# A change to a kernel

A Trainium2 kernel in raw Bass for eight cores. Each change is traced through the code before it is run; then its result is given, and at the end why.

## The inputs

From the reference program:

~~~python
kernel_name = 'mk_rec_standalone_d1_rec_r8_442ca6'
~~~

The reference program's inputs, by name, type and shape, before any split over the cores:

~~~text
r_input_ids: int32 [2048, 64]
L0_rec_item_emb: float32 [25001, 64]
L0_rec_pos_emb: float32 [64, 64]
L0_rec_ln1_g: float32 [2, 64]
L0_rec_ln1_b: float32 [2, 64]
L0_rec_Wq: float32 [2, 64, 64]
L0_rec_bq: float32 [2, 64]
L0_rec_Wk: float32 [2, 64, 64]
L0_rec_bk: float32 [2, 64]
L0_rec_Wv: float32 [2, 64, 64]
L0_rec_bv: float32 [2, 64]
L0_rec_ln2_g: float32 [2, 64]
L0_rec_ln2_b: float32 [2, 64]
L0_rec_W1: float32 [2, 64, 64]
L0_rec_b1: float32 [2, 64]
L0_rec_W2: float32 [2, 64, 64]
L0_rec_b2: float32 [2, 64]
L0_rec_lnf_g: float32 [64]
L0_rec_lnf_b: float32 [64]
L0_rec_out_item_emb: float32 [25000, 64]
~~~

## The kernel

This version passes the check below. Parts that the changes do not touch are left out, as marked.

~~~python
from contextlib import ExitStack
import concourse.bass as bass
from concourse import mybir
F32 = mybir.dt.float32
BF16 = mybir.dt.bfloat16
I32 = mybir.dt.int32
ALU = mybir.AluOpType
ACT = mybir.ActivationFunctionType
AX = mybir.AxisListType.X
P = 128
CORES = 8
LANES = 4
WIDE = 2
TILES = 8
PAIRS = TILES // 2
# ... lines 16 to 24 left out
    def at(self, n, *name):
        return n * self.per_pass + self.index[name]
    def start(self, n):
        return n * self.per_pass
def each(*names):
    return [(name, v) for name in names for v in range(WIDE)]
# ... lines 31 to 33 left out
def recommender(nc, ids, item_emb, pos_emb, wqT, wkT, wv, w1, w2, cols, rows, out_emb, const, out):
    B, S = ids.shape
    NI, D = item_emb.shape
# ... lines 37 to 40 left out
    PASSES = B // BATCH
# ... lines 42 to 50 left out
    SBUFS = 7
    SEQS = LANES * PASSES
    PER = 1
# ... lines 54 to 59 left out
    ROUNDS = [(k, e) for k in range(RAW_LOADS) for e in range(2) if e == 0 or (k + 1) * CHUNK <= NO]
    assert NO % WINDOW in (0, WINDOW // 2) and (NO % CHUNK) % (2 * EL) == 0 and (NO % CHUNK) // (2 * EL) <= P
    ctx = ExitStack()
    with ctx:
        def sem(name):
            return ctx.enter_context(nc.semaphore(name))
# ... lines 66 to 71 left out
        def sb(name, shape, dt=F32):
            return ph1.enter_context(nc.sbuf_tensor("s_" + name, shape, dt))
        ident = sb("ident", [P, P])
        maskid = sb("maskid", [P, P], BF16)
        ones_b = sb("ones_b", [P, P], BF16)
        later = sb("later", [P, 512], BF16)
        ksel = sb("ksel", [P, 512], BF16)
# ... lines 79 to 82 left out
        bd = {k: sb("bd_" + k, [P, P]) for k in ("m", "w1", "w2", "w1b", "w2b")}
        bdv = sb("bdv", [P, P])
        bdg = sb("bdg", [P, 2])
# ... lines 86 to 94 left out
        bv3 = sb("bv3", [P, PAIRS * P], BF16)
        gsum = sb("gsum", [P, 2])
        idx_all = sb("idx_all", [P, T], I32)
        kept_all = sb("kept_all", [P, T])
        last_i = sb("last_i", [P, PASSES], I32)
        last_all = sb("last_all", [P, PASSES])
        LN = range(LANES)
        GR = range(LANES // WIDE)
        work = sb("work", [P, 14, 512])
        def slot(i):
            return work[:, i, :]
        def tiles(i):
            return work[:, i, :].rearrange("p (t f) -> p t f", f=D)
        tokens = sb("tokens", [P, SEQS, TILES, D])
        def SEQ(n, u):
            return tokens[:, n * LANES + u]
        G = [slot(v) for v in range(WIDE)]
# ... lines 112 to 120 stand in the diff
        def S2N(u, n):
            spare = u < WIDE and n % 2
            return (S2Nb[:, u, :] if spare else S2[:, LANES + u, :]).rearrange("p (t f) -> p t f", f=D)
        cstage = S2[:, 0:5, :].rearrange("p a f -> p (a f)")
        idf, idn = S2[:, 5, 0:P], S2[:, 5, P:2 * P]
        ids_in = S2[:, 5, 2 * P:3 * P].bitcast(I32)
        wq_d = S2[0:D, 6, 0:256].rearrange("p (l f) -> p l f", l=2)
# ... lines 128 to 132 left out
        cenE, zmE = ends[:, 0:D], ends[:, D:2 * D]
        hatE = ends[:, P:2 * P]
        finE = ends[:, 2 * P:3 * P]
        yTE, hTE, zE = (ends[0:D, i * P:(i + 1) * P] for i in (3, 4, 5))
        ebn = sb("ebn", [P, 6])
        es = {k: sb("es_" + k, [P, 1]) for k in ("sum", "diff", "m2", "rho", "tmp", "rstd")}
        bn = sb("bn", [P, LANES, 2, TILES, 6])
# ... lines 140 to 146 stand in the diff
        last_now = sb("last_now", [P, 1])
        kept_now = sb("kept_now", [P, LANES * TILES])
        rbn = sb("rbn", [P, 6])
        rs = {k: sb("rs_" + k, [P, 1]) for k in
              ("sum", "diff", "m2", "rho", "tmp", "rstd", "mean",
               "qsum", "qm", "max", "negmax", "den", "rden", "ra", "rb")}
        rhat = sb("rhat", [P, D])
        Q2 = sb("Q2", [P, D])
        rT = sb("rT", [D, P])
        G2B = sb("G2B", [P, LANES, 32])
        idrow = work[:, 10:14, :].rearrange("p n f -> p (n f)").bitcast(I32)
# ... lines 158 to 160 left out
        P2T = sb("P2T", [P, PAIRS, P])
# ... lines 162 to 164 left out
        pl = [ph1.enter_context(nc.psum_tensor(f"pl{u}", [P, 512], F32)) for u in LN]
# ... lines 166 to 184 left out
        const_set = sem("const_set")
        gathered = [[sem(f"gathered{h}_{i}") for i in range(TILES // PER)] for h in range(2)]
# ... lines 187 to 193 left out
        dve_g = [sem(f"dve_g{g}") for g in GR]
        act_g = [sem(f"act_g{g}") for g in GR]
        pe_g = [sem(f"pe_g{g}") for g in GR]
        dve_row = sem("dve_row")
        act_row = sem("act_row")
        pe_row = sem("pe_row")
        dve_steps = (each("cen1", "hat1") + [("qs",), ("qsr",), ("qtok",)] + [("qrow", k) for k in range(4)]
                     + [(name, v) for v in range(WIDE) for name in ("max", "shift")]
# ... lines 202 to 208 stand in the diff
        DL = [Steps(dve_g[g], dve_steps) for g in GR]
        AL = [Steps(act_g[g], act_steps) for g in GR]
        PL = [Steps(pe_g[g], pe_steps) for g in GR]
        DR = Steps(dve_row, [("now",), ("kept",), ("xlm",), ("abn",)] + norm_steps("_a")
                   + [("mean",), ("hat",), ("gain",), ("q",), ("qsum",), ("qm",), ("g2",), ("flag2",),
                      ("max",), ("negmax",), ("rden",), ("ra",), ("rb",)] + [("p2T", k) for k in range(PAIRS)]
                   + [("a2a",), ("a2",), ("x2a",), ("x2",)])
        AR = Steps(act_row, [("qT",), ("exp",), ("a2T",)])
# ... lines 217 to 223 left out
        AE = Steps(act_end, [("yT",), ("hT",), ("fin",)])
        PE = Steps(pe_end, [("yT",), ("h",), ("o",), ("z",), ("fin",)])
        product = sem("product")
        banks = [po[0], po[1], pl[0], pl[1], pl[2], pl[3]]
# ... lines 228 to 234 left out
            used[2 * pair] += 1
            used[2 * pair + 1] += 1
            home.append((2 * pair, used[2 * pair]))
        first_two = next(i for i in range(STORES) if home[i][0] == 2)
        first_three = next(i for i in range(STORES) if home[i][0] == 4)
        ids_tiles = ids.rearrange("b s -> (b s)").rearrange("(q r p) -> r q p", r=TR, p=P)
        ids_rows = ids.rearrange("b s -> (b s)").rearrange("(c x a p) -> c a x p", x=PAIRS, a=2, p=P)
# ... lines 242 to 248 stand in the diff
        LOADS = 20 + 2 * LANES
        CW = [("ident", ident), ("maskid", maskid), ("later", later), ("ksel", ksel), ("rsel", rsel), ("other", other),
              ("abrow", abrow), ("ab01", ab01)]
        SET_ACT = 5
        SET_IDX, SET_KEPT = 8, 9
        SET_DVE = SET_KEPT + 2 + 3 + 7 + 3 + 2
        FILL_FIRST = 4
        def setup_sp(sp):
            sp.dma_start(ids_in[0:TR], ids_tiles[:, 0], allow_slow_non_contiguous=True).then_inc(ids_loaded, 16)
            sp.dma_start(fill_row[:], item_emb[NI - 1:NI].broadcast_to([P, D])).then_inc(fill_in, 16)
            sp.dma_start(pos[0:S, :], pos_emb).then_inc(pos_in[0], 16)
            sp.dma_start(pos[S:P, :], pos_emb).then_inc(pos_in[1], 16)
# ... lines 261 to 264 left out
            into = [(t[h * D:(h + 1) * D, h * D:(h + 1) * D], w) for t, w in
                    ((bdv, wv[0]), (bd["w1"], w1[0]), (bd["w2"], w2[0]), (bd["w1b"], w1[1]), (bd["w2b"], w2[1])) for h in range(2)]
# ... lines 267 to 278 left out
            for n in range(PASSES):
                for u in LN:
                    sp.dma_start(idrow[32 * u + 16:32 * u + 18, n * 512:(n + 1) * 512].rearrange("a (x p) -> a x p", p=P),
                                 ids_rows[n * LANES + u]).then_inc(ids_in_rows, 16)
# ... lines 283 to 303 left out
        def table_act(act, rounds):
            for r in rounds:
# ... lines 306 to 309 left out
                nc.scalar.activation(embT[:, at:at + n * items // 2].rearrange("q (p a) -> q p a", a=items // 2)[:, :, EL * e:EL * e + EL],
                                     po[r % 2][:, :].rearrange("q (a p) -> q p a", a=EL)[:, 0:n, :], ACT.Copy).then_inc(emb_put, 1)
                if e == 1 and load + RAWS < RAW_LOADS:
                    load_raw(act, load + RAWS)
        def setup_act(act):
            act.dma_start(ident[:], const[:, 0:P]).then_inc(ident_in, 16)
            act.dma_start(cstage[:, 0:const.shape[1]], const[:, :]).then_inc(const_in, 16)
            act.wait_ge(set_pe, 2 + 4)
            nc.scalar.activation(bd["m"][0:D, 0:D], pr[0:D, 0:D], ACT.Copy, scale=0.125).then_inc(set_act, 1)
            nc.scalar.activation(bd["m"][D:P, D:P], pr[D:P, 0:D], ACT.Copy, scale=0.125).then_inc(set_act, 1)
            nc.scalar.activation(m2dup[:, 0:D], pr[0:D, 64:128], ACT.Copy, scale=0.125).then_inc(set_act, 1)
            nc.scalar.activation(m2dup[:, D:P], pr[0:D, 64:128], ACT.Copy, scale=0.125).then_inc(set_act, 1)
            nc.scalar.activation(cbias[:, :], pr[:, 128:130], ACT.Copy, scale=0.125).then_inc(set_act, 1)
        def setup_pool(pool):
# ... lines 324 to 327 left out
            for ab in range(2):
                for u in LN:
                    nc.gpsimd.memset(G2B[ab * D:ab * D + D, u, 16 + ab:17 + ab], 1.0).then_inc(cleared, 1)
# ... lines 331 to 334 left out
        def setup_pe(pe):
            pe.wait_ge(set_dve, 7)
            pe.wait_ge(ident_in, 16)
            nc.tensor.transpose(pl[0][:, 0:TR], idf[0:TR], ident[0:TR, 0:TR]).then_inc(set_pe, 1)
            nc.tensor.transpose(pl[1][:, 0:TR], idn[0:TR], ident[0:TR, 0:TR]).then_inc(set_pe, 1)
# ... lines 340 to 344 left out
        def setup_dve(dve):
# ... lines 346 to 354 left out
            done(nc.vector.tensor_tensor(idn[0:TR], idn[0:TR], idf[0:TR], ALU.add))
# ... lines 356 to 358 left out
            done(nc.vector.tensor_scalar(idn[0:TR], idn[0:TR], float(MASK_ID), None, ALU.not_equal))
            assert k[0] == SET_IDX - 1
            dve.wait_ge(fill_in, 16)
            def fill(q):
                nc.vector.tensor_copy(tokens[:, q], fill_row[:].unsqueeze(1).broadcast_to([P, TILES, D])).then_inc(filled, 1)
            for q in range(FILL_FIRST):
                fill(q)
            dve.wait_ge(set_pe, 2)
            done(nc.vector.tensor_copy(idx_all[:, 0:TR], pl[0][:, 0:TR]))
            done(nc.vector.tensor_copy(kept_all[:, 0:TR], pl[1][:, 0:TR]))
            assert k[0] == SET_KEPT
            for q in range(FILL_FIRST, SEQS):
                fill(q)
            def constants():
# ... lines 373 to 380 stand in the diff
                if step == 0:
                    dve.wait_ge(loaded, 16 * LOADS)
                    dve.wait_ge(cleared, CLEARED_ALL)
                    done(nc.vector.tensor_copy(last_all[:], last_i[:]))
                elif step == 1:
                    done(nc.vector.tensor_scalar(last_all[:], last_all[:], float(MASK_ID), None, ALU.not_equal))
                elif step == 2:
                    done(nc.vector.tensor_reduce(gsum[:, 0:1], row0[:, 0, :], AX, ALU.add))
                elif step == 3:
                    done(nc.vector.tensor_reduce(gsum[:, 1:2], row0[:, 1, :], AX, ALU.add))
                elif step == 4:
                    done(nc.vector.tensor_scalar(gsum[:, 0:1], gsum[:, 0:1], -0.5, None, ALU.mult))
                elif step == 5:
                    done(nc.vector.tensor_copy(bvb[:, 0, :], bv))
                elif step == 6:
                    done(nc.vector.tensor_copy(bvt[:, 0, :], bvb[:, 0, :]))
                elif step == 7:
# ... lines 398 to 404 left out
                elif step == 11:
                    done(nc.vector.tensor_copy(bvb[:, 2, :], bvt[:, 3, :]))
                else:
                    part = step - 12
                    for x in range(PAIRS):
                        m = nc.vector.tensor_copy(bv3[32 * part:32 * part + 1, x * P:x * P + P].rearrange("p (t f) -> p t f", f=D),
# ... lines 411 to 413 left out
            done(nc.vector.tensor_copy(dupI[0:D, :], ident[0:D, 0:D]))
            done(nc.vector.tensor_copy(dupI[D:P, :], ident[D:P, D:P]))
            for step in range(15):
                weights(step)
            dve.wait_ge(ids_in_rows, 16 * LANES * PASSES)
            nc.vector.tensor_scalar(idflag[:].rearrange("p n f -> p (n f)"), idrow, float(MASK_ID), None, ALU.is_equal).then_inc(idflag_made, 1)
            assert k[0] == SET_DVE
        def all_set(engine):
# ... lines 422 to 428 stand in the diff
            engine.wait_ge(seq_made, (n * LANES + u + 1) * (TILES // PER))
        def flat(tile, lo=0, hi=512):
            return tile.rearrange("p t f -> p (t f)")[:, lo:hi] if len(tile.shape) == 3 else tile[:, lo:hi]
        def turn(bank, tile, pairs=PAIRS):
            for x in range(pairs):
                m = nc.tensor.transpose(bank[:, x * P:(x + 1) * P], flat(tile, x * P, (x + 1) * P), ident[:])
            return m
        def end_pe(pe, c, step):
            if step == "yT":
                pe.wait_ge(dve_end, DE.at(c, "hatb"))
                m = nc.tensor.transpose(pr[0:D, 0:P], cenE, ident[:])
            elif step == "h":
                pe.wait_ge(act_end, AE.at(c, "yT"))
                m = nc.tensor.matmul(pr[0:D, 0:P], bd["w1b"][0:D, 0:D], yTE, start=True, stop=True)
            elif step == "o":
                pe.wait_ge(act_end, AE.at(c, "hT"))
                m = nc.tensor.matmul(pr[0:D, 0:P], bd["w2b"][0:D, 0:D], hTE, start=True, stop=True)
# ... lines 446 to 452 left out
        def end_act(act, c, step):
            act.wait_ge(pe_end, PE.at(c, {"hT": "h"}.get(step, step)))
# ... lines 455 to 475 left out
        def end_dve(dve, c, step):
# ... lines 477 to 479 left out
            elif step == "z":
                dve.wait_ge(pe_end, PE.at(c, "o"))
                nc.vector.scalar_tensor_tensor(out=zE, in0=pr[0:D, 0:P], scalar=col[0:D, 11:12], in1=yTE,
                                               op0=ALU.add, op1=ALU.add).then_inc(dve_end, 1)
# ... lines 484 to 488 left out
            else:
                dve.wait_ge(act_end, AE.at(c, "fin"))
                nc.vector.tensor_copy(hid[:, c * BATCH:(c + 1) * BATCH].rearrange("p (u t s) -> p u s t", u=LANES, s=2),
                                      finE.rearrange("p (u s t) -> p u s t", u=LANES, t=TILES)[:, :, 0:2, :]).then_inc(dve_end, 1)
# ... lines 493 to 495 left out
        def multiply(pe, items):
            for k in items:
                c, at, w = window(k)
                b, use = home[k]
                if k % ITEMS == 0:
                    pe.wait_ge(dve_end, DE.at(c, "hid"))
                    pe.wait_ge(emb_put, len(ROUNDS))
                if k == first_two:
                    pe.wait_ge(act_g[0], AL[0].at(LAST, "s2N", WIDE - 1))
                if k == first_three:
                    pe.wait_ge(act_g[1], AL[1].at(LAST, "s2N", WIDE - 1))
                if use > 1:
                    pe.wait_ge(left[b], use - 1)
                    pe.wait_ge(left[b + 1], use - 1)
                for half in range(2):
                    for odd in range(2):
                        h = slice(odd * D, odd * D + D)
                        m = nc.tensor.matmul(banks[b + odd][half * BATCH:half * BATCH + BATCH, 0:w], hid[h, c * BATCH:(c + 1) * BATCH],
                                             embT[h, at // 2 + half * w:at // 2 + half * w + w], start=True, stop=True, skip_group_check=True)
                        if half == 1:
                            m.then_inc(product, 1)
        def leave(engine, items, odds=range(2)):
            for k in items:
                c, at, w = window(k)
                b, use = home[k]
                if k >= SBUFS:
                    engine.wait_ge(stored[k % SBUFS], 32 * (k // SBUFS))
                for odd in odds:
                    engine.wait_ge(product, 2 * k + odd + 1)
                    to = outs[k % SBUFS][:, 0:2 * w].rearrange("p (n h) -> p n h", h=2)[:, :, odd]
# ... lines 526 to 530 left out
        def half_pe(pe, first=None, second=None, rows=None, done=None, end=None, slices={}, table=((), ())):
            def point(name):
                return slices.get(name, ())
            if first is not None:
                g, n = first
                lanes = [(v, g * WIDE + v) for v in range(WIDE)]
            if second is not None:
                g2, n2 = second
                lanes2 = [(v, g2 * WIDE + v) for v in range(WIDE)]
            if second is not None:
                for v, u in lanes2:
                    pe.wait_ge(dve_g[g2], DL[g2].at(n2, "prob", v))
                    turn(pl[u], XN[u]).then_inc(pe_g[g2], 1)
            if first is not None:
                for v, u in lanes:
                    if not (isinstance(n, int) and n == 0):
                        pe.wait_ge(act_g[g], AL[g].start(n))
                    sequence_made(pe, n, u)
                    turn(pl[u], SEQ(n, u)).then_inc(pe_g[g], 1)
            if rows is not None:
                for gg in GR:
                    pe.wait_ge(dve_g[gg], DL[gg].at(rows, "last", 1))
                if first is not None:
                    pe.wait_ge(dve_g[1 - g], DL[1 - g].at(n, "qs"))
# ... lines 555 to 558 left out
            multiply(pe, point("a"))
            if done is not None:
                pe.wait_ge(dve_row, DR.at(done, "p2T", PAIRS - 1))
                for u in LN:
                    for x in range(PAIRS):
                        m = nc.tensor.matmul(pr[32 * u:32 * u + 32, 0:P], P2T[:, x, 32 * u:32 * u + 32],
                                             S2N(u, done)[:, 2 * x:2 * x + 2, :].rearrange("p t f -> p (t f)"),
                                             start=(x == 0), stop=(x == PAIRS - 1), skip_group_check=True)
                m.then_inc(pe_row, 1)
            if end is not None:
# ... lines 569 to 581 stand in the diff
                    pe.wait_ge(dve_g[g], DL[g].at(n, "hat1", v))
                    turn(pl[u], XN[u]).then_inc(pe_g[g], 1)
                pe.wait_ge(dve_z[g], DZ[g].at(n, "kflag"))
                if rows is not None:
                    pe.wait_ge(dve_row, DR.at(rows, "xlm"))
                elif g == 1:
                    pe.wait_ge(dve_g[0], DL[0].at(n, "qs"))
                elif n > 0:
                    pe.wait_ge(dve_g[1], DL[1].at(n - 1, "qs"))
                if done is not None:
                    pe.wait_ge(dve_row, DR.at(done, "g2"))
                nc.tensor.transpose(pm[:, 0:P], kflag[g][:].rearrange("p u t -> p (u t)"), ident[:]).then_inc(pe_g[g], 1)
            if done is not None:
                pe.wait_ge(dve_row, DR.at(done, "a2"))
                nc.tensor.transpose(pr[0:D, 0:P], A2[:], ident[:]).then_inc(pe_row, 1)
# ... lines 597 to 603 stand in the diff
                    pe.wait_ge(act_g[g], AL[g].at(n, "qT", v))
                    nc.tensor.matmul(pl[u][:], bd["m"][:], QT[u][:], start=True, stop=True).then_inc(pe_g[g], 1)
            if done is not None:
# ... lines 607 to 612 stand in the diff
                for x in range(PAIRS):
                    m = nc.tensor.matmul(pl[u][:, x * P:(x + 1) * P], KT[u][:, x * P:(x + 1) * P], bdv[:],
                                         start=False, stop=(x == PAIRS - 1), skip_group_check=True)
                m.then_inc(pe_g[g], 1)
            def query_sums():
                pe.wait_ge(act_g[g], AL[g].at(n, "kflagT"))
                for v, u in lanes:
                    for x in range(PAIRS):
                        at = AT_Q + v * TILES + 2 * x
# ... lines 622 to 644 stand in the diff
                pe.wait_ge(dve_row, DR.at(rows, "q"))
# ... lines 646 to 653 stand in the diff
                nc.tensor.matmul(pm[:, AT_G:AT_G + P], m2dup[:], rT[:], start=True, stop=True).then_inc(pe_row, 1)
                if end is not None:
                    pe.wait_ge(act_end, AE.at(end, "fin"))
                pe.wait_ge(dve_row, DR.at(rows, "g2"))
                for u in LN:
                    m = nc.tensor.matmul(pr[32 * u:32 * u + 32, :], G2B[:, u, :], S2T[u][:], start=True, stop=False, skip_group_check=True)
                m.then_inc(pe_row, 1)
            if second is not None:
                for v, u in lanes2:
                    pe.wait_ge(dve_g[g2], DL[g2].at(n2, "hat2", v))
                    turn(pl[u], XN[u]).then_inc(pe_g[g2], 1)
            if done is not None:
                end_pe(pe, done, "yT")
            multiply(pe, point("g"))
            if rows is not None:
                pe.wait_ge(dve_row, DR.at(rows, "flag2"))
# ... lines 670 to 685 stand in the diff
                    for x in range(PAIRS):
                        m = nc.tensor.transpose(pl[u][:, x * P:(x + 1) * P], S2T[u][:, x * P:(x + 1) * P], ident[:])
                    m.then_inc(pe_g[g2], 1)
            if done is not None:
                end_pe(pe, done, "o")
                end_pe(pe, done, "z")
            multiply(pe, point("i"))
            if rows is not None:
                pe.wait_ge(act_row, AR.at(rows, "exp"))
                for x in range(PAIRS):
                    m = nc.tensor.transpose(pr[:, x * P:(x + 1) * P], P2[:, x * P:(x + 1) * P], ident[:])
                m.then_inc(pe_row, 1)
            multiply(pe, point("j"))
        def half_act(act, first=None, second=None, rows=None, done=None, end=None, slices={}, table=((), ())):
            def point(name):
                return slices.get(name, ())
            if second is not None:
                g2, n2 = second
# ... lines 704 to 713 stand in the diff
                for v, u in lanes:
                    act.wait_ge(pe_g[g], PL[g].at(n, "keyT", v))
                    nc.scalar.activation(KT[u][:], pl[u][:], ACT.Copy).then_inc(act_g[g], 1)
            table_act(act, table[0])
            leave(nc.scalar, point("a"))
            if end is not None:
                end_act(act, end, "fin")
            leave(nc.scalar, point("b"))
            if first is not None:
                for v, u in lanes:
                    act.wait_ge(pe_g[g], PL[g].at(n, "hatT", v))
                    nc.scalar.activation(QT[u][:], pl[u][:], ACT.Identity, scale=col[:, 0:1], bias=col[:, 1:2]).then_inc(act_g[g], 1)
                act.wait_ge(pe_g[g], PL[g].at(n, "kflagT"))
                nc.scalar.activation(kflagT[g][:], pm[:, 0:P], ACT.Copy).then_inc(act_g[g], 1)
            if done is not None:
                act.wait_ge(pe_row, PR.at(done, "a2T"))
                nc.scalar.activation(rT[:], pr[0:D, 0:P], ACT.Copy).then_inc(act_row, 1)
            leave(nc.scalar, point("c"))
            if first is not None:
                for v, u in lanes:
                    act.wait_ge(pe_g[g], PL[g].at(n, "g", v))
                    nc.scalar.activation(G[v][:], pl[u][:], ACT.Identity, bias=cbias[:, 0:1]).then_inc(act_g[g], 1)
            leave(nc.scalar, point("d"))
            if first is not None:
                for v, u in lanes:
                    act.wait_ge(pe_g[g], PL[g].at(n, "v", v))
                    nc.scalar.activation(VG[:, u].rearrange("p x f -> p (x f)"), pl[u][:], ACT.Copy).then_inc(act_g[g], 1)
            table_act(act, table[1])
            leave(nc.scalar, point("e"))
            if rows is not None:
                act.wait_ge(pe_row, PR.at(rows, "qT"))
                nc.scalar.activation(rT[:], pm[0:D, AT_T:AT_T + P], ACT.Copy).then_inc(act_row, 1)
            leave(nc.scalar, point("f"))
            if second is not None:
                for v, u in lanes2:
                    act.wait_ge(pe_g[g2], PL[g2].at(n2, "yT", v))
                    nc.scalar.activation(QT[u][:], pl[u][:], ACT.Identity, scale=col[:, 2:3], bias=col[:, 3:4]).then_inc(act_g[g2], 1)
# ... lines 751 to 753 left out
            def weights_exp(v, u):
                act.wait_ge(dve_g[g], DL[g].at(n, "shift", v))
                nc.scalar.activation(XN[u][:], XN[u][:], ACT.Exp).then_inc(act_g[g], 1)
# ... lines 757 to 761 left out
            if second is not None:
                for v, u in lanes2:
                    act.wait_ge(pe_g[g2], PL[g2].at(n2, "h", v))
                    nc.scalar.activation(KT[u][:], pl[u][:], ACT.Relu, bias=col[:, 4:5]).then_inc(act_g[g2], 1)
# ... lines 766 to 770 left out
            if rows is not None:
                act.wait_ge(dve_row, DR.at(rows, "negmax"))
                nc.scalar.activation(P2[:], pr[:], ACT.Exp, bias=rs["negmax"][:, 0:1], accum_out=rs["den"][:, 0:1]).then_inc(act_row, 1)
            if second is not None:
                for v, u in lanes2:
                    act.wait_ge(pe_g[g2], PL[g2].at(n2, "s2N", v))
                    nc.scalar.activation(flat(S2N(u, n2)), pl[u][:], ACT.Copy).then_inc(act_g[g2], 1)
# ... lines 778 to 816 left out
        def half_dve(dve, first=None, second=None, rows=None, done=None, end=None, slices={}, table=((), ())):
            if first is not None:
                g, n = first
                lanes = [(v, g * WIDE + v) for v in range(WIDE)]
                mine = slice(g * WIDE, (g + 1) * WIDE)
            if second is not None:
                g2, n2 = second
                lanes2 = [(v, g2 * WIDE + v) for v in range(WIDE)]
# ... lines 825 to 834 left out
            def first_norm():
                token_stats(*lanes[0])
                token_stats(*lanes[1])
                dve.wait_ge(dve_b[g], n * WIDE + WIDE)
                for name in CHAIN:
                    norm_step(dve, name, {q: sz[q][:, mine, 1, :] for q in sz}, lambda i: bn[:, mine, 1, :, i],
                              dve_z[g], lambda step: DZ[g].at(n, step))
                for v, u in lanes:
                    nc.vector.scalar_tensor_tensor(out=XN[u][:], in0=bc(sz["sum"][:, u, 1, :]), scalar=-0.5, in1=SEQ(n, u),
                                                   op0=ALU.mult, op1=ALU.add).then_inc(dve_g[g], 1)
                nc.vector.tensor_scalar(kflag[g][:, 0:WIDE, 0:TILES], sz["sum"][:, mine, 1, :], 0.0, None, ALU.is_equal).then_inc(dve_z[g], 1)
                for v, u in lanes:
                    dve.wait_ge(dve_z[g], DZ[g].at(n, "rstd"))
                    dve.wait_ge(dve_g[g], DL[g].at(n, "cen1", v))
                    nc.vector.tensor_tensor(XN[u][:], XN[u][:], bc(sz["rstd"][:, u, 1, :]), ALU.mult).then_inc(dve_g[g], 1)
            def attention_stats(v, u, chain):
                dve.wait_ge(pe_g[g2], PL[g2].at(n2, "xtok", v))
                for t in range(TILES):
                    m = nc.vector.bn_stats(bn[:, u, 0, t, :], pl[u][:, t * D:(t + 1) * D])
                    if t == TILES - 1:
# ... lines 855 to 863 stand in the diff
                                               op0=ALU.mult, op1=ALU.add).then_inc(dve_g[g2], 1)
            def scale(v, u):
                dve.wait_ge(dve_g[g2], DL[g2].at(n2, "cen2", v))
                nc.vector.tensor_tensor(XN[u][:], XN[u][:], bc(sz["rstd"][:, u, 0, :]), ALU.mult).then_inc(dve_g[g2], 1)
            def shifted_scores(v, u):
                dve.wait_ge(pe_g[g], PL[g].at(n, "s", v))
                nc.vector.tensor_reduce(st["max"][:, u, :], pl[u][:].rearrange("p (k j) -> p k j", j=S), AX, ALU.max).then_inc(dve_g[g], 1)
                dve.wait_ge(dve_g[g], DL[g].at(n, "max", v))
                nc.vector.scalar_tensor_tensor(out=XN[u][:], in0=pl[u][:].rearrange("p (k j) -> p k j", j=S), scalar=MASKED,
                                               in1=bc(st["max"][:, u, :]), op0=ALU.max, op1=ALU.subtract).then_inc(dve_g[g], 1)
            def query_mask(step):
                if step == "half":
                    dve.wait_ge(pe_g[g], PL[g].at(n, "qs"))
                    nc.vector.scalar_tensor_tensor(out=st["qs"][:, mine, :], in0=sz["sum"][:, mine, 1, :], scalar=gsum[:, 0:1],
                                                   in1=pm[:, AT_Q:AT_Q + WIDE * TILES].rearrange("p (u t) -> p u t", t=TILES),
                                                   op0=ALU.mult, op1=ALU.add).then_inc(dve_g[g], 1)
                elif step == "times":
                    dve.wait_ge(dve_g[g], DL[g].at(n, "qs"))
# ... lines 882 to 894 stand in the diff
                dve.wait_ge(dve_g[g], DL[g].at(n, "den", v))
                nc.vector.reciprocal(st["rden"][:, u, :], st["den"][:, u, :]).then_inc(dve_g[g], 1)
                dve.wait_ge(dve_g[g], DL[g].at(n, "rden", v))
                nc.vector.tensor_tensor(st["rq"][:, u, :], st["rden"][:, u, :], st["qrow"][:, u, :], ALU.mult).then_inc(dve_g[g], 1)
                dve.wait_ge(dve_g[g], DL[g].at(n, "rq", v))
                nc.vector.tensor_tensor(XN[u][:], XN[u][:], bc(st["rq"][:, u, :]), ALU.mult).then_inc(dve_g[g], 1)
            def next_layer(v, u):
                dve.wait_ge(pe_g[g2], PL[g2].at(n2, "o", v))
                nc.vector.scalar_tensor_tensor(out=S2T[u], in0=pl[u][:], scalar=col[:, 8:9], in1=QT[u],
                                               op0=ALU.add, op1=ALU.add).then_inc(dve_g[g2], 1)
            def last_tokens():
                dve.wait_ge(dve_g[g2], DL[g2].at(n2, "seq2", WIDE - 1))
                if n2 > 0:
                    dve.wait_ge(pe_row, PR.at(n2 - 1, "xl"))
                for ab in range(2):
                    h = slice(64 * ab, 64 * ab + 64)
                    nc.vector.tensor_copy(LT[h, mine2, 0:16].rearrange("p u (s x a) -> p u s x a", s=2, a=2)[:, :, :, :, ab],
                                          S2[h, mine2, :].rearrange("p u (x s k) -> p u s x k", s=2, k=S)[:, :, :, :, S - 1]).then_inc(dve_g[g2], 1)
# ... lines 913 to 916 left out
            if done is not None:
# ... lines 918 to 921 left out
                nc.vector.scalar_tensor_tensor(out=A2[:], in0=pr[:, D:P], scalar=rs["rb"][:, 0:1], in1=A2[:],
                                               op0=ALU.mult, op1=ALU.add).then_inc(dve_row, 1)
            if rows is not None:
                nc.vector.tensor_copy(last_now[:], last_all[:, bass.ds(rows, 1)]).then_inc(dve_row, 1)
                nc.vector.tensor_copy(kept_now[:], kept_all[:, bass.ds(rows * (LANES * TILES), LANES * TILES)]).then_inc(dve_row, 1)
# ... lines 927 to 947 left out
            if done is not None:
                dve.wait_ge(pe_row, PR.at(done, "o2"))
                nc.vector.tensor_tensor(X2a[:], pr[:, P:P + D], row[:, 2, :], ALU.add).then_inc(dve_row, 1)
                dve.wait_ge(dve_row, DR.at(done, "x2a"))
                nc.vector.scalar_tensor_tensor(out=X2[:, bass.ds(done, 1), :].rearrange("p n f -> p (n f)"), in0=X2a[:],
                                               scalar=rs["qm"][:, 0:1], in1=Q2[:], op0=ALU.mult, op1=ALU.add).then_inc(dve_row, 1)
            if rows is not None:
                nc.vector.tensor_scalar(rs["mean"][:], rs["sum"][:], 0.5, None, ALU.mult).then_inc(dve_row, 1)
            if second is not None:
                dve.wait_ge(dve_g[g2], DL[g2].at(n2, "bn2", WIDE - 1))
            for name in CHAIN:
# ... lines 959 to 971 left out
                elif name == "times":
                    dve.wait_ge(dve_row, DR.at(rows, "gain"))
                    nc.vector.tensor_tensor(Q2[:], rhat[:], row[:, 1, :], ALU.add).then_inc(dve_row, 1)
                elif name == "e1":
                    dve.wait_ge(dve_row, DR.at(rows, "q"))
                    nc.vector.tensor_reduce(rs["qsum"][:], Q2[:], AX, ALU.add).then_inc(dve_row, 1)
                elif name == "poly":
                    dve.wait_ge(dve_row, DR.at(rows, "qsum"))
                    nc.vector.tensor_scalar(rs["qm"][:], rs["qsum"][:], 0.0, None, ALU.not_equal).then_inc(dve_row, 1)
# ... lines 981 to 983 left out
            if rows is not None:
                dve.wait_ge(pe_row, PR.at(rows, "g2"))
                nc.vector.scalar_tensor_tensor(out=G2B[:, :, 0:16], in0=pm[:, AT_G:AT_G + P].rearrange("p (u r) -> p u r", r=32)[:, :, 0:16],
                                               scalar=cbias[:, 1:2], in1=abrow[:].rearrange("p (u r) -> p u r", r=32)[:, :, 0:16],
                                               op0=ALU.add, op1=ALU.mult).then_inc(dve_row, 1)
# ... lines 989 to 1015 left out
            if rows is not None:
                dve.wait_ge(act_row, AR.at(rows, "exp"))
                nc.vector.reciprocal(rs["rden"][:], rs["den"][:]).then_inc(dve_row, 1)
                dve.wait_ge(dve_row, DR.at(rows, "rden"))
                nc.vector.tensor_tensor(rs["ra"][:], rs["rden"][:], ab01[:, 0:1], ALU.mult).then_inc(dve_row, 1)
                nc.vector.tensor_tensor(rs["rb"][:], rs["rden"][:], ab01[:, 1:2], ALU.mult).then_inc(dve_row, 1)
# ... lines 1022 to 1034 left out
        SHARE = 5
        def share(i):
            mine = range(min(i * SHARE, len(ROUNDS)), min(i * SHARE + SHARE, len(ROUNDS)))
# ... lines 1038 to 1054 left out
        with nc.Block() as block:
# ... lines 1056 to 1069 left out
            def _(pool):
# ... lines 1071 to 1082 left out
                def place(j):
                    q, t = j * PER // TILES, j * PER % TILES
                    here = tokens[:, q, t:t + PER, :]
                    pool.wait_ge(gathered[q % 2][t // PER], (q // 2 + 1) * (16 * PER))
                    nc.gpsimd.tensor_tensor(here, here, pos[:].unsqueeze(1).broadcast_to([P, PER, D]), ALU.add).then_inc(pos_added, 1)
                    pool.wait_ge(pos_added, j + 1)
                    nc.gpsimd.tensor_tensor(here, here, bc(kept_all[:, j * PER:(j + 1) * PER]), ALU.mult).then_inc(seq_made, 1)
# ... lines 1090 to 1115 left out
def _constants():
# ... lines 1117 to 1119 left out
    ident = np.eye(P)
    key = np.arange(512)
    later = (key[None, :] % 64 > i[:, None])
    r = p % 32
    col_t = 2 * (key // P) + (key % P) // 64
    ksel = (r[:, None] == col_t[None, :]) & (r[:, None] < 8)
# ... lines 1126 to 1134 left out
def kernel(**inputs):
# ... lines 1136 to 1143 left out
    rows = np.stack([x["ln1_g"][0], x["ln1_b"][0], x["bv"][0], x["ln1_g"][1], x["ln1_b"][1], x["bv"][1]])
# ... lines 1145 to 1155 left out
    shape = (users, x["out_item_emb"].shape[0])
# ... lines 1157 to 1160 left out
~~~

## The check

Each version is built for the chip and then run in the instruction-level simulator with its race detector on. The run must end, and the outputs must be finite and agree with the reference within bounds. A version can fail by a data race, a semaphore race, a deadlock, NaN or inf, wrong values, a read of memory that it has not written, or a refusal by the build. The simulator fills memory that was never written with NaN and refuses most reads of bytes that still belong to an earlier tile. The race detector takes semaphore waits and drains, with what follows from them, as order. Queue order serves between TensorE's matmuls and transposes, except in the row-tile case below; on another engine it does not order a compute instruction's write after an earlier compute instruction's read, whatever the distance. It also counts as data races, when nothing orders them, two engines on one PSUM bank and 32-partition quadrant, reads included; two matmuls from different row tiles of one tiling mode into one bank and quadrant; and two Pool instructions in which different Q7 cores both read or both write the same 16 partitions, the cores being counted from each operand's start partition. A wait on an engine's compute instruction covers its earlier compute instructions. Most reads of SBUF or PSUM bytes last written under another tensor's name are refused, padding included.

## Change 1, to the kernel above

~~~diff
--- before.py
+++ after.py
@@ -112,9 +112,16 @@
         XN = [tiles(i) for i in (2, 3, 10, 11)]
         KT = [slot(i) for i in (4, 5, 8, 9)]
         QT = [slot(i) for i in (6, 7, 12, 13)]
-        BLK = [sb(f"BLK{v}", [P, TILES, P]) for v in range(WIDE)]
+        PT = [sb(f"PT{v}", [P, 512]) for v in range(WIDE)]
         VG = sb("VG", [P, LANES, PAIRS, P])
         RES = [VG[:, u].rearrange("p x f -> p (x f)") for u in LN]
+        def by_user(rows, s):
+            return rows.rearrange("p w (x s i) -> p s (w x) i", s=2, i=S)[:, s]
+        def res_of(g, s):
+            return by_user(VG[:, g * WIDE:(g + 1) * WIDE].rearrange("p w x f -> p w (x f)"), s)
+        def hats_of(g, s):
+            at = (6, 12)[g]
+            return by_user(work[:, at:at + WIDE, :], s)
         S2 = sb("S2", [P, 2 * LANES, 512])
         S2T = [S2[:, u, :] for u in LN]
         S2Nb = sb("S2Nb", [P, WIDE, 512])
@@ -140,7 +147,8 @@
         sz = {k: sb("sz_" + k, [P, LANES, 2, TILES]) for k in
               ("sum", "diff", "m2", "rho", "tmp", "rstd")}
         st = {k: sb("st_" + k, [P, LANES, TILES]) for k in
-              ("max", "den", "rden", "rq", "qs", "qsr", "qtok", "qrow")}
+              ("max", "den", "rden", "rq", "qs", "qsr", "qrow")}
+        qtok = sb("st_qtok", [P, LANES + 1, TILES])
         kflag = [sb(f"kflag{g}", [P, LANES, 32]) for g in GR]
         kflagT = [sb(f"kflagT{g}", [P, P], BF16) for g in GR]
         XLM = sb("XLM", [P, D])
@@ -202,7 +210,7 @@
                      + [(name, v) for v in range(WIDE) for name in ("den", "rden", "rq", "prob")]
                      + each("res1", "bn2") + each("cen2", "hat2", "seq2") + [("last", 0), ("last", 1)])
         act_steps = (each("keyT", "qT") + [("kflagT",)] + each("g")
-                     + each("v", "exp") + [(h, v) for v in range(WIDE) for h in ("pA", "pB")] + each("yT", "hT", "s2N"))
+                     + each("v", "exp") + each("pT", "yT", "hT", "s2N"))
         pe_steps = each("keyT", "hatT") + [("kflagT",)] + each("g", "v") + [("qs",)] + each("s", "pT", "pv", "xtok", "yT", "h", "o", "s2N")
         DZ = [Steps(dve_z[g], norm_steps("") + [("kflag",)]) for g in GR]
         DY = [Steps(dve_y[g], norm_steps("")) for g in GR]
@@ -242,7 +250,7 @@
         ids_last = ids.rearrange("(n u t s) j -> u s t n j", u=LANES, t=TILES, s=2)
         def bc(ap, w=D):
             return ap.unsqueeze(2).broadcast_to([ap.shape[0], ap.shape[1], w])
-        zeros = [bd["m"], bd["w1"], bd["w2"], bdv, bdg, bd["w1b"], bd["w2b"], last_i, G2B, bv3, BLK[0], BLK[1], P2T,
+        zeros = [bd["m"], bd["w1"], bd["w2"], bdv, bdg, bd["w1b"], bd["w2b"], last_i, G2B, bv3, P2T,
                  kflag[0], kflag[1], LT, X2]
         CLEARED = len(zeros) + 1
         CLEARED_ALL = CLEARED + 2 * LANES
@@ -373,8 +381,14 @@
                 dve.wait_ge(const_in, 16)
                 at = 0
                 for name, tile in CW:
-                    if name != "ident":
-                        nc.vector.tensor_copy(tile[:], cstage[:, at:at + tile.shape[1]]).then_inc(const_set, 1)
+                    here = cstage[:, at:at + tile.shape[1]]
+                    if name == "ksel":
+                        nc.vector.tensor_copy(tile[0:32], here[0:32]).then_inc(const_set, 1)
+                        for ab in range(2):
+                            nc.vector.tensor_copy(tile[32:64].rearrange("p (x a i) -> p a x i", a=2, i=S)[:, ab],
+                                                  here[32:64].rearrange("p (x a i) -> p a x i", a=2, i=S)[:, 1 - ab]).then_inc(const_set, 1)
+                    elif name != "ident":
+                        nc.vector.tensor_copy(tile[:], here).then_inc(const_set, 1)
                     at += tile.shape[1]
             def weights(step):
                 bv = row0[:, 2, :]
@@ -422,7 +436,7 @@
             engine.wait_ge(loaded, 16 * LOADS)
             engine.wait_ge(cleared, CLEARED_ALL)
             engine.wait_ge(set_act, SET_ACT)
-            engine.wait_ge(const_set, len(CW) - 1)
+            engine.wait_ge(const_set, len(CW) - 1 + 2)
             engine.wait_ge(set_dve, SET_DVE)
             engine.wait_ge(idflag_made, 1)
         def sequence_made(engine, n, u):
@@ -569,13 +583,18 @@
                 end_pe(pe, end, "fin")
             if second is not None:
                 for v, u in lanes2:
-                    pe.wait_ge(act_g[g2], AL[g2].at(n2, "pB", v))
-                    for t in range(TILES):
-                        ab, x = t % 2, t // 2
-                        m = nc.tensor.matmul(pl[u][64 * ab:64 * ab + 64, x * P:(x + 1) * P], VG[:, u, x, D * ab:D * ab + D], BLK[v][:, t, :],
-                                             start=True, stop=True, skip_group_check=True)
-                    m.then_inc(pe_g[g2], 1)
-            multiply(pe, point("b"))
+                    pe.wait_ge(act_g[g2], AL[g2].at(n2, "pT", v))
+                for v, u in lanes2:
+                    for x in range(PAIRS):
+                        for ab in range(2):
+                            at = x * P + D * (ab ^ v)
+                            for s in range(2):
+                                h = slice(64 * s, 64 * s + 64)
+                                m = nc.tensor.matmul(pl[lanes2[s][1]][64 * ab:64 * ab + 64, (v * PAIRS + x) * S:(v * PAIRS + x + 1) * S],
+                                                     VG[h, u, x, D * ab:D * ab + D], PT[v][h, at:at + S],
+                                                     start=True, stop=True, skip_group_check=True)
+                                if (v, x, ab) == (WIDE - 1, PAIRS - 1, 1):
+                                    m.then_inc(pe_g[g2], 1)
             if first is not None:
                 for v, u in lanes:
                     pe.wait_ge(act_g[g], AL[g].at(n, "keyT", v))
@@ -597,7 +616,7 @@
             multiply(pe, point("c"))
             if second is not None:
                 for v, u in lanes2:
-                    pe.wait_ge(dve_g[g2], DL[g2].at(n2, "res1", v))
+                    pe.wait_ge(dve_g[g2], DL[g2].at(n2, "res1", WIDE - 1))
                     turn(pl[u], RES[u]).then_inc(pe_g[g2], 1)
             if first is not None:
                 for v, u in lanes:
@@ -607,6 +626,16 @@
                 pe.wait_ge(act_row, AR.at(done, "a2T"))
                 nc.tensor.matmul(pr[:, P:P + D], rT[:], wv2[:], start=True, stop=True).then_inc(pe_row, 1)
             multiply(pe, point("d"))
+            def quarters(ready, w, of):
+                for v, u in lanes2:
+                    pe.wait_ge(act_g[g2], AL[g2].at(n2, ready, v))
+                for ab in range(2):
+                    h = slice(64 * ab, 64 * ab + 64)
+                    for v, u in lanes2:
+                        to = 64 * (ab ^ v)
+                        m = nc.tensor.matmul(pl[u][to:to + 64, :], bd[w][h, h], of[u][h, :], start=True, stop=True, skip_group_check=True)
+                        if ab == 1:
+                            m.then_inc(pe_g[g2], 1)
             def values(v, u):
                 pe.wait_ge(act_g[g], AL[g].at(n, "g", v))
                 nc.tensor.matmul(pl[u][:], ones_b[:], bv3[:], start=True, stop=False, skip_group_check=True)
@@ -622,23 +651,27 @@
                         m = nc.tensor.matmul(pm[:, at:at + 2], KT[u][:, x * P:(x + 1) * P], bdg[:],
                                              start=True, stop=True, skip_group_check=True)
                 m.then_inc(pe_g[g], 1)
-            def scores(v, u):
-                pe.wait_ge(act_g[g], AL[g].at(n, "v", v))
-                nc.tensor.matmul(pl[u][:], maskid[:], later[:], start=True, stop=False, skip_group_check=True)
-                for x in range(PAIRS):
-                    nc.tensor.matmul(pl[u][:, x * P:(x + 1) * P], ksel[32 * v:32 * v + TILES, x * P:(x + 1) * P],
-                                     kflagT[g][32 * v:32 * v + TILES, :], start=False, stop=False, skip_group_check=True)
+            def scores():
+                for v, u in lanes:
+                    pe.wait_ge(act_g[g], AL[g].at(n, "v", v))
+                    nc.tensor.matmul(pl[u][:], maskid[:], later[:], start=True, stop=False, skip_group_check=True)
+                    for x in range(PAIRS):
+                        nc.tensor.matmul(pl[u][:, x * P:(x + 1) * P], ksel[32 * v:32 * v + TILES, x * P:(x + 1) * P],
+                                         kflagT[g][32 * v:32 * v + TILES, :], start=False, stop=False, skip_group_check=True)
                 for k in range(TILES):
                     for ab in range(2):
                         h = slice(64 * ab, 64 * ab + 64)
-                        m = nc.tensor.matmul(pl[u][h, k * S:(k + 1) * S], G[v][h, k * S:(k + 1) * S], KT[u][h, k * S:(k + 1) * S],
-                                             start=False, stop=(k == TILES - 1), skip_group_check=True)
-                m.then_inc(pe_g[g], 1)
+                        for v, u in lanes:
+                            to = 64 * (ab ^ v)
+                            m = nc.tensor.matmul(pl[u][to:to + 64, k * S:(k + 1) * S], G[v][h, k * S:(k + 1) * S], KT[u][h, k * S:(k + 1) * S],
+                                                 start=False, stop=(k == TILES - 1), skip_group_check=True)
+                            if (k, ab) == (TILES - 1, 1):
+                                m.then_inc(pe_g[g], 1)
             if first is not None:
                 values(*lanes[0])
                 values(*lanes[1])
                 query_sums()
-                scores(*lanes[0])
+                scores()
             table_pe(pe, table[1])
             multiply(pe, point("e"))
             if rows is not None:
@@ -646,8 +679,6 @@
                 if first is not None:
                     pe.wait_ge(dve_g[g], DL[g].at(n, "qs"))
                 nc.tensor.transpose(pm[0:D, AT_T:AT_T + P], Q2[:], ident[:]).then_inc(pe_row, 1)
-            if first is not None:
-                scores(*lanes[1])
             multiply(pe, point("f"))
             if rows is not None:
                 pe.wait_ge(act_row, AR.at(rows, "qT"))
@@ -670,16 +701,12 @@
                 nc.tensor.matmul(pr[:], rsel[:], flag2[:], start=False, stop=False, skip_group_check=True)
                 nc.tensor.matmul(pr[:], maskid[:], other[:], start=False, stop=True, skip_group_check=True).then_inc(pe_row, 1)
             if second is not None:
-                for v, u in lanes2:
-                    pe.wait_ge(act_g[g2], AL[g2].at(n2, "yT", v))
-                    nc.tensor.matmul(pl[u][:], bd["w1"][:], QT[u][:], start=True, stop=True).then_inc(pe_g[g2], 1)
+                quarters("yT", "w1", QT)
             if done is not None:
                 end_pe(pe, done, "h")
             multiply(pe, point("h"))
             if second is not None:
-                for v, u in lanes2:
-                    pe.wait_ge(act_g[g2], AL[g2].at(n2, "hT", v))
-                    nc.tensor.matmul(pl[u][:], bd["w2"][:], KT[u][:], start=True, stop=True).then_inc(pe_g[g2], 1)
+                quarters("hT", "w2", KT)
             if second is not None:
                 for v, u in lanes2:
                     pe.wait_ge(dve_g[g2], DL[g2].at(n2, "seq2", v))
@@ -704,10 +731,7 @@
                 lanes2 = [(v, g2 * WIDE + v) for v in range(WIDE)]
                 for v, u in lanes2:
                     act.wait_ge(pe_g[g2], PL[g2].at(n2, "pT", v))
-                    for s in range(2):
-                        h = slice(64 * s, 64 * s + 64)
-                        nc.scalar.activation(BLK[v][h, :, h], pl[u][h, :].rearrange("p (k i) -> p k i", i=S),
-                                             ACT.Copy).then_inc(act_g[g2], 1)
+                    nc.scalar.activation(PT[v][:], pl[u][:], ACT.Copy).then_inc(act_g[g2], 1)
             if first is not None:
                 g, n = first
                 lanes = [(v, g * WIDE + v) for v in range(WIDE)]
@@ -855,9 +879,10 @@
                         m.then_inc(dve_g[g2], 1)
                     if t % 2:
                         row_chain(chain + t // 2)
-            def residual(v, u):
-                dve.wait_ge(pe_g[g2], PL[g2].at(n2, "pv", v))
-                nc.vector.tensor_tensor(flat(RES[u]), pl[u][:], QT[u][:], ALU.add).then_inc(dve_g[g2], 1)
+            def residual(s, bank):
+                dve.wait_ge(pe_g[g2], PL[g2].at(n2, "pv", WIDE - 1))
+                nc.vector.tensor_tensor(res_of(g2, s), pl[bank][:].rearrange("p (q i) -> p q i", i=S), hats_of(g2, s),
+                                        ALU.add).then_inc(dve_g[g2], 1)
             def center(v, u):
                 nc.vector.scalar_tensor_tensor(out=XN[u][:], in0=bc(sz["sum"][:, u, 0, :]), scalar=-0.5,
                                                in1=pl[u][:].rearrange("p (t f) -> p t f", f=D),
@@ -882,13 +907,15 @@
                     nc.vector.tensor_tensor(st["qsr"][:, mine, :], st["qs"][:, mine, :], sz["rstd"][:, mine, 1, :], ALU.mult).then_inc(dve_g[g], 1)
                 elif step == "newton":
                     dve.wait_ge(dve_g[g], DL[g].at(n, "qsr"))
-                    nc.vector.tensor_scalar(st["qtok"][:, mine, :], st["qsr"][:, mine, :], gsum[:, 1:2], 0.0, ALU.add, ALU.not_equal).then_inc(dve_g[g], 1)
+                    nc.vector.tensor_scalar(qtok[:, mine, :], st["qsr"][:, mine, :], gsum[:, 1:2], 0.0, ALU.add, ALU.not_equal).then_inc(dve_g[g], 1)
                 elif step in ("e1", "e2"):
                     s = 0 if step == "e1" else 1
                     dve.wait_ge(dve_g[g], DL[g].at(n, "qtok"))
-                    for ab in range(2):
-                        nc.vector.tensor_copy(st["qrow"][64 * ab:64 * ab + 64, mine, s::2],
-                                              st["qtok"][64 * s:64 * s + 64, mine, ab::2]).then_inc(dve_g[g], 1)
+                    flags = qtok[64 * s:64 * s + 64].rearrange("p u t -> p (u t)")
+                    at = g * WIDE * TILES
+                    for r, (lo, step) in enumerate(((at, TILES + 1), (at + 1, TILES - 1))):
+                        nc.vector.tensor_copy(st["qrow"][64 * r:64 * r + 64, mine, s::2],
+                                              flags[:, lo:lo + WIDE * step].rearrange("p (v c) -> p v c", c=step)[:, :, 0:TILES - 1:2]).then_inc(dve_g[g], 1)
             def softmax_weights(v, u):
                 dve.wait_ge(act_g[g], AL[g].at(n, "exp", v))
                 nc.vector.tensor_reduce(st["den"][:, u, :], XN[u][:], AX, ALU.add).then_inc(dve_g[g], 1)
~~~

### Trace

1. Hunks in order.
 - BLK goes, `PT[v]` [P,512] arrives, with views `by_user`, `res_of`, `hats_of` over VG and work.
 - `st["qtok"]` becomes `qtok` [P,5,8].
 - Act steps pA/pB become `each("pT")`.
 - `zeros` loses the two BLK tiles.
 - ksel is copied in three parts and the const_set target rises by 2.
 - The pv matmuls are split by user s, and `multiply(pe, point("b"))` is deleted.
 - The xtok turn waits for res1 of lane 1.
 - `quarters` replaces the w1/w2 matmuls.
 - `scores()` handles both lanes together.
 - ACT writes PT.
 - `residual(s, bank)` is new, and the qrow copies are rewritten.

2. PT and its counts. ACT does one Copy per lane with one increment on act_g, so `each("pT", ...)` matches 2. PE waits `AL[g2].at(n2, "pT", v)` for both v before the first pv matmul, so both banks have been read and both PT tiles fully written. Can the next half overwrite PT while pv reads it? ACT's next copy waits for a later PE pT transpose. That is issued after the pv matmuls, and MATMULs complete in order. Closed.

3. ksel. CW has 8 entries, of which 7 are not ident, and ksel issues 3 increments instead of 1. That gives 9, and `len(CW) - 1 + 2` = 9. Rows 64 to 127 of ksel are no longer written. Printed reads are `ksel[32 * v:32 * v + TILES, ...]`, rows 0-7 and 32-39, both written. The views are [32,4,64] on both sides.

4. scores. Lane 0 sends rows ab to partitions 64ab; lane 1 sends rows ab to 64(1-ab). For lane 1 the key flags must follow. Output partition m gets flag row r where ksel[r, xP+m] is set, and the swapped copy `here[..., 1 - ab]` selects tile 2x+1-m//64, which is the tile now there. Does a bank × quadrant receive both 64-row tiles? In lane 1's bank, row tile 0 writes 64-127 and row tile 1 writes 0-63; in lane 0's bank they write 0-63 and 64-127. They stay disjoint. Each lane's mask matmul starts its bank and all later ones use start=False. The increments come at k=7, ab=1, v=0 and then v=1, in the order s0, s1. After s0 only lane 1's bank is written, so DVE may read lane 0's bank.

5. Lane 1 scores now run before the q transpose. The wait `AL[g].at(n, "v", v)` needs ACT's evacuation of PE's v, which precedes it in PE order. No cycle is visible in the printed waits.

6. qrow. Wanted: qrow[64r+i, v, 2x+s] = qtok[64s+i, v, 2x+(r^v)]. For r=0, lo=at, c=9: v=0 gives 0,2,4,6; v=1 gives 9,11,13,15, which is lane 1 with t=1,3,5,7. For r=1, lo=at+1, c=7: v=0 gives 1,3,5,7; v=1 gives 8,10,12,14, t=0,2,4,6. All correct. The largest slice, g=1 and r=0, is 16:34 inside 40. The furthest element read is 16+15=31, so the unwritten fifth lane is never read. Rebinding `step` is harmless because `s` is set first. The copies still give 4 increments.

7. pv. PT[v] holds (s,j) on partitions and xP+64r+i on columns, with r=ab^v, matching `at = x * P + D * (ab ^ v)`. First trip v=0,x=0,ab=0: s=0 reads rows 0-63 into the lane 0 bank, columns 0-63; s=1 reads rows 64-127 into the lane 1 bank. A middle trip v=1,x=0 writes columns 256-319; the last writes 448-511. Each bank hears only one row tile, so the row-tile rule in the Trainium skill, "PSUM — Partial Sum Buffer", is kept. Every product is a single start/stop matmul, so cleared bits lose no partial sum. The two final matmuls, s=0 and s=1, give the two pv increments.

8. residual. It waits `PL[g2].at(n2, "pv", WIDE - 1)`, so every VG read is finished before VG is overwritten. The bank's q=(v,x) matches `(w x)`: w stride 512 equals 4 × 128, so the grouping merges. hats_of starts at slot 6 or 12, the QT slots of each group. The operands are one PSUM and one SBUF input, output in SBUF, which is legal. The calls lie in left-out lines; if they still pass (v, u), then s=v and bank=u are the right pair. PE's turn waits for both res1 steps, needed since each residual fills half of both RES tiles.

9. quarters. w1 sends lane 1's halves crosswise and w2 sends them crosswise again, so S2T is in normal order. Both diagonal blocks of w1 and w2 carry the same weights by `into`. The relu bias `col[:, 4:5]` would have to be equal on both halves; its contents lie in a left-out part. Banks are free because both lanes' yT or hT are waited for first. Row tiles stay in disjoint quadrants. The increments at ab=1 come in v order.

10. `zeros` loses two entries and CLEARED is derived from its length. Space shrinks: BLK took 8192 bytes per partition and PT takes 4096, with qtok 32 bytes more.

11. The deleted `multiply(pe, point("b"))`. ACT still has `leave(nc.scalar, point("b"))`, and leave waits `product` ≥ 2k+odd+1. If some half passes items under "b", PE never issues them and product stays 2 short per item. The leave of the last items would then wait for ever, and earlier ones would be released by the wrong item. If "b" is empty in every slices dict, both calls do nothing. The dicts are in left-out lines, so the printed lines do not settle this. The hunk puts no replacement elsewhere.

12. Weighing. All counts, index maps, row tiles and bank handovers in the new arithmetic close. The riskiest new access is the VG overwrite in residual, closed by the wait on pv WIDE-1. The main open matter is point "b". Were it used, a hang would come on every schedule, but no printed line shows an item there. The forecast is a pass, with deadlock as the main alternative.

Verdict before the run: it passes the check (chance of passing: 70 in 100).

### Result

The version deadlocked.

~~~text
DeadlockException: Deadlock detected!
simulate(): machine quiescent with 29 timeline(s) still parked — deadlock:
  core 0 I-103: parked on SemWait { wait: SyncWait { sync_type: semaphore, id: 159, ant_name: Some("left0"), wait_mode: sem_ge_imm, wait_value: Some(1), wait_reg: None }, receive_overhead_ns: 0 }
  core 0 I-1290: parked on SemWait { wait: SyncWait { sync_type: semaphore, id: 158, ant_name: Some("product"), wait_mode: sem_ge_imm, wait_value: Some(1), wait_reg: None }, receive_overhead_ns: 8 }
  core 0 I-2794: parked on SemWait { wait: SyncWait { sync_type: semaphore, id: 159, ant_name: Some("left0"), wait_mode: sem_ge_imm, wait_value: Some(1), wait_reg: None }, receive_overhead_ns: 12 }
[cut]
~~~

## Trying a fix

Step 11 of the trace already describes this fault: `multiply(pe, point("b"))` was deleted while `leave(nc.scalar, point("b"))` stayed. The message shows it: one timeline is parked on `product` for value 1, the first increment ever, and two on `left0` for 1, which follows a first leave. The message is cut after three of its 29 timelines.

~~~diff
--- before.py
+++ after.py
@@ -596,4 +596,5 @@
                                 if (v, x, ab) == (WIDE - 1, PAIRS - 1, 1):
                                     m.then_inc(pe_g[g2], 1)
+            multiply(pe, point("b"))
             if first is not None:
                 for v, u in lanes:
~~~

With the call back at its old place, PE issues the items of point "b" before it needs their banks again, so `product` reaches 1 and the leaves can raise `left0`. No other count changes. The risk is a second fault that the hang hid: the left-out calls of `residual`, the left-out `col` table behind the crosswise relu bias, or a race in the new row tiles. The trace closed the printed parts, so a pass is more likely. Chance of passing: 77 in 100.

The patched version passed the check.

The run confirms that the restored call ends the deadlock and that the rest of change 1 passes beside it; no run tested its other hunks alone, and the patched version was not run on a chip. The dicts that fill point "b" are left out; that the point carries items follows from the two runs, which differ only in this call. The patch cures the fault: the products that `leave` waits for are issued again. It takes back the one deleted line, keeps the new attention layout and adds no wait beyond those inside `multiply`. The printed code shows no other place to mend.

## Why change 1 failed

The rule comes from the code: every item that ACT or another engine is to `leave` must be multiplied on PE, in the order that `product` counts, at a point that PE can reach without waiting for that leave. Before the change the paired calls kept it. PE itself likely stops too, at `pe.wait_ge(left[b], use - 1)`, if a later item reuses the bank of an item never multiplied. A chip would hang too, since the Trainium skill's "Debugging Trainium Hangs" names unsatisfiable semaphore waits as a cause; not run.

The trace in hindsight. Step 11 found the exact place. Step 12 then gave an unprinted schedule the benefit of the doubt and forecast a pass. The printed code spoke against that: a lettered point paired between PE and ACT was removed on one side only, with no replacement and no change to the ACT side. An empty point would have made the removal needless in a diff about attention layout.

Step 11 also described the failure incompletely. It let PE run on to the later items, so that earlier leaves were released by the wrong item and the last ones starved. It did not apply `if use > 1: pe.wait_ge(left[b], use - 1)`, which can stop PE itself once an earlier use of the bank was never multiplied. The run stopped before any product was counted.

The counts of steps 2, 3, 6, 7 and 10 hold on recounting, and the patched version passed with those hunks in place.

To carry over. When a diff that restructures one stage also deletes one side of a paired producer and consumer call at a named point, look for the surviving side and treat the pair as broken unless the point is shown to be empty or its items are still produced and consumed in order, at a point that the producer can reach without waiting for that consumer. Follow the missing count through bank-reuse waits such as `left[b]`, which can stop the producer as well.
